# A change to a kernel

A Trainium2 kernel in raw Bass. Each change is traced through the code before it is run; then its result is given, and at the end why.

## The inputs

From the reference program:

~~~python
kernel_name = 'mk_gnn_preln_d4_gnn_r32_900d8f'
~~~

The reference program's inputs, by name, type and shape:

~~~text
x: float32 [256, 512]
src: int32 [4352]
dst: int32 [4352]
edge_weight: float32 [4352]
L0_gnn_W: float32 [512, 512]
L0_gnn_b: float32 [512]
L0_gnn_diffusion_weights: float32 [4]
L1_gnn_Ws: float32 [8, 512, 64]
L1_gnn_Wb: float32 [8, 64]
L1_gnn_a_w: float32 [8, 128]
L1_gnn_a_b: float32 [8]
L2_gnn_W_l: float32 [512, 512]
L2_gnn_b_l: float32 [512]
L2_gnn_W_r: float32 [512, 512]
L2_gnn_gamma: float32 [512]
L2_gnn_beta: float32 [512]
L3_gnn_weight: float32 [512, 512]
~~~

## The kernel

This version passes the check below. Parts that the changes do not touch are left out, as marked.

~~~python
from contextlib import ExitStack
import concourse.bass as bass
from concourse import mybir
ALU = mybir.AluOpType
ACT = mybir.ActivationFunctionType
F32 = mybir.dt.float32
BF16 = mybir.dt.bfloat16
F32R = mybir.dt.float32r
I32 = mybir.dt.int32
P = 128
EPS = 1e-5
SLOPE = 0.2
STEEP = 4.0
NO_EDGE = -1e30
FLOOR = -1e29
TINY = 1e-30
def gnn_program(nc: bass.Bass, x, edges, edge_w, w0, ws, wl_T, wr_T, w3_T, rows, cols, out):
    N, D = x.shape
    E = edge_w.shape[0] * edge_w.shape[1]
    H, DP = 8, 64
    NT = N // P
    KT = D // P
    ET = E // P
    PAIRS = ET // 2
    CHUNKS = [(0, 1), (1, 4), (4, 9), (9, 14), (14, PAIRS)]
    HP = H // 2
    HALF = H // 2
    ZB = 4
    CGB = 0
    with ExitStack() as ctx:
        def sb(name, shape, dt=F32):
            return ctx.enter_context(nc.sbuf_tensor(name, shape, dt))
        sems = {}
        def sem(name):
            sems[name] = ctx.enter_context(nc.semaphore(name))
            return sems[name]
# ... lines 37 to 42 left out
        node_id = sb("node_id", [P, N, 2], BF16)
        src_hot = sb("src_hot", [P, PAIRS, N, 2], BF16)
        dst_hot = sb("dst_hot", [P, PAIRS, N, 2], BF16)
        src_w = [sb(f"src_w{i}", [P, PAIRS, N, 2], BF16) for i in range(3)]
        xs = [sb(f"x{i}", [P, NT, D]) for i in range(2)]
        xs = [xs[i % 2] for i in range(5)]
        hs = [sb(f"h{i}", [P, NT, D]) for i in range(2)]
        hs = [hs[i % 2] for i in range(4)]
        hT = [sb(f"hT{i}", [P, KT, N]) for i in range(2)]
        hT = [hT[i % 2] for i in range(3)]
        aggT = [sb("aggT", [P, KT, N])] * 2
        w0_s, ws_s, wl_s, wr_s, w3_s = (sb(f"w_{n}", [P, KT, D]) for n in ("l0", "l1", "l2l", "l2r", "l3"))
        rows_s = sb("rows_s", [P, rows.shape[1]])
        cols_s = sb("cols_s", [P, cols.shape[1]])
        b0_b = rows_s[:, 0:D]
# ... lines 58 to 68 left out
        prod = [sb("prod", [P, KT, D])[:, :, :], probs[:, 4:8].rearrange("p h t n -> p h (t n)")]
        prod_b = [hs[1][:, j, :] for j in range(2)]
        v_s = sb("v_s", [P, KT + 1, 2, H])
        ident_r = sb("ident_r", [16, 16], F32R)
        wx = sb("wx", [P, NT, H, DP])
        cnt = sb("cnt", [P, NT, N])
        cnt_T = sb("cnt_T", [P, NT, N])
# ... lines 76 to 92 left out
        sd = sb("sd", [P, 4, NT])
        rs = sb("rs", [P, 4, NT])
        nmr = sb("nmr", [P, 4, NT])
        hwb = aggT[0][:].rearrange("p (t j) n -> p t (j n)", t=NT)
        tu = sb("tu", [P, NT, 2, H])
        tuT = [sb(f"tuT_{part}", [16, N], F32R) for part in ("high", "low")]
        zmax = sb("zmax", [P, NT, H])
# ... lines 100 to 113 left out
        bank = [ctx.enter_context(nc.psum_tensor(f"bank{i}", [P, 512], F32)) for i in range(8)]
        def halves(b):
            return bank[b][:, :].rearrange("p (a n) -> p a n", a=2)
        MIX = 4
        BY_DVE = (3, 5, 7)
        TB = (3, 6, 7)
        for name in ("ld_edges", "ld_ew", "ld_x0", "ld_x1", "ld_w0", "ld_ws", "ld_wl", "ld_wr",
                     "ld_w3", "ld_rows", "ld_cols", "node_ids", "ident_ok", "eye_ok", "eye_w_ok", "x2_beta", "identr_ok", "prod_ok", "zero_ok",
                     "edges_ok", "ew_ok", "hot_ok", "srcw0_ok", "srcw1_ok", "srcw2_ok",
                     "counts_pe", "cnt_dve", "cnt_act", "cntT_pe", "cntT_ok", "sym_ok", "dinv_ok", "rsum_ok", "y2s_ok",
                     "poly0_ok", "prod1_pe", "poly1_ok", "prod2_pe", "poly2_ok",
                     "mask_ok", "rdeg_ok", "rdegb_pe", "cntmean_ok",
                     "h0T_pe", "h0T_act", "h0T_act2", "hw_pe", "hwb_ok", "mix_pe", "mixrelu_ok", "sum0_ok", "nmean0_ok", "sq0_ok", "rs0_ok",
                     "v_ok", "vb_ok", "h1T_pe", "h1T_act", "h1T_dve", "tu_pe", "tu_ok", "tuT_pe", "tuT_ok", "tuT_lo",
                     "ub_pe", "zmax_ok", "top_ok", "smax_ok", "shift_ok", "wx_pe", "wx_ok",
                     "relu4_ok", "t4_ok", "leaky_ok", "exp_ok", "term_ok", "termT_pe", "probs_act", "probs_dve", "att_pe", "scaled_ok", "x2_ok",
                     "h2T_pe", "h2T_act", "h2T_dve", "agg2_pe", "agg2_act", "agg2_dve", "l2_pe", "relu_ok", "bn_ok", "bnsd_ok",
                     "bnaff_ok", "y_ok", "yT_pe", "weighed_pe", "wT_ok",
                     "agg3_pe", "agg3_act", "agg3_dve", "l3_pe", "x_ok", "warm_ok", "stored", "dve_own", "act_own", "pool_own"):
            sem(name)
        for layer in range(4):
            for name in ("mv", "sd", "nmr", "h_act", "h_dve"):
                sem(f"ln{layer}_{name}")
        S = sems
        block = ctx.enter_context(nc.Block())
        @block.sync
        def _(sp):
            sp.dma_start(edges_i[:], edges).then_inc(S["ld_edges"], 16)
            sp.dma_start(ew[:], edge_w).then_inc(S["ld_ew"], 16)
            sp.dma_start(xs[0][:, 0, :], x[0:P, :]).then_inc(S["ld_x0"], 16)
            sp.dma_start(xs[0][:, 1, :], x[P:N, :]).then_inc(S["ld_x1"], 16)
            sp.dma_start(w0_s[:], w0.rearrange("(k p) n -> p k n", p=P)).then_inc(S["ld_w0"], 16)
            sp.dma_start(rows_s[:], rows.broadcast_to([P, rows.shape[1]])).then_inc(S["ld_rows"], 16)
            sp.dma_start(cols_s[:], cols).then_inc(S["ld_cols"], 16)
            for dst, src, name in ((ws_s, ws, "ld_ws"),
                                   (wr_s, wr_T, "ld_wr"), (wl_s, wl_T, "ld_wl"), (w3_s, w3_T, "ld_w3")):
                sp.dma_start(dst[:], src.rearrange("(k p) n -> p k n", p=P)).then_inc(S[name], 16)
            for t in range(NT):
                sp.wait_ge(S["x_ok"], t + 1)
                sp.dma_start(out[t * P:(t + 1) * P, :], xs[4][:, t, :]).then_inc(S["stored"], 16)
            sp.wait_ge(S["stored"], 16 * NT)
        @block.gpsimd
        def _(pool):
            nc.gpsimd.memset(eps_s[:], EPS).then_inc(S["zero_ok"], 1)
            nc.gpsimd.iota(node_id[:], pattern=[[1, N], [0, 2]], base=0, channel_multiplier=0,
                           allow_small_or_imprecise_dtypes=True).then_inc(S["node_ids"], 1)
            nc.gpsimd.memset(ident[:], 0.0).then_inc(S["pool_own"], 1)
            nc.gpsimd.memset(eye[:], 0.0).then_inc(S["pool_own"], 1)
            pool.wait_ge(S["pool_own"], 2)
            pool.wait_ge(S["ld_ew"], 16)
            nc.gpsimd.tensor_copy(ew_part[:, 0, :], ew[:]).then_inc(S["ew_ok"], 1)
            pool.wait_ge(S["ew_ok"], 1)
            nc.gpsimd.tensor_tensor(ew_rest[:, 0, :], ew[:], ew_part[:, 0, :], ALU.subtract).then_inc(S["pool_own"], 1)
            pool.wait_ge(S["pool_own"], 3)
            nc.gpsimd.tensor_copy(ew_part[:, 1, :], ew_rest[:, 0, :]).then_inc(S["ew_ok"], 1)
            pool.wait_ge(S["ew_ok"], 2)
            nc.gpsimd.tensor_tensor(ew_lo32[:], ew_rest[:, 0, :], ew_part[:, 1, :], ALU.subtract).then_inc(S["ew_ok"], 1)
            pool.wait_ge(S["ew_ok"], 3)
            nc.gpsimd.affine_select(out=ident[:], in_=ident[:], compare_op=ALU.not_equal, fill=1.0, base=0,
                                    pattern=[[-1, P]], channel_multiplier=1).then_inc(S["ident_ok"], 1)
            pool.wait_ge(S["ident_ok"], 1)
            nc.gpsimd.affine_select(out=eye[:], in_=eye[:], compare_op=ALU.not_equal, fill=1.0, base=0,
                                    pattern=[[P, NT], [-1, N]], channel_multiplier=1).then_inc(S["eye_ok"], 1)
            pool.wait_ge(S["eye_ok"], 1)
            def middle_part(c):
                a, b = CHUNKS[c]
                pool.wait_ge(S["hot_ok"], 2 * c + 2)
                nc.gpsimd.tensor_tensor(
                    src_w[1][:, a:b], src_hot[:, a:b],
                    ew_part[:, 1, 2 * a:2 * b].rearrange("p (g i) -> p g i", i=2).unsqueeze(2).broadcast_to([P, b - a, N, 2]),
                    ALU.mult).then_inc(S["srcw1_ok"], 1)
                pool.wait_ge(S["srcw1_ok"], c + 1)
            def score_products(j):
                nc.gpsimd.tensor_tensor(prod[j], ws_s[:], a_b[:, j].unsqueeze(1).broadcast_to([P, KT, D]), ALU.mult
                                        ).then_inc(S["prod_ok"], 1)
                pool.wait_ge(S["prod_ok"], 2 * j + 1)
                nc.gpsimd.tensor_tensor(prod_b[j], wb_b, a_b[:, j], ALU.mult).then_inc(S["prod_ok"], 1)
                pool.wait_ge(S["prod_ok"], 2 * j + 2)
            for c in range(3):
                middle_part(c)
            pool.wait_ge(S["ld_rows"], 16)
            pool.wait_ge(S["ld_ws"], 16)
            score_products(0)
            score_products(1)
            middle_part(3)
            middle_part(4)
            for h in range(H):
                pool.wait_ge(S["relu4_ok"], h + 1)
                nc.gpsimd.tensor_tensor(term[h % ZB], term[h % ZB], z_s[h % ZB], ALU.add).then_inc(S["leaky_ok"], 1)
                pool.wait_ge(S["leaky_ok"], h + 1)
            for t, name in enumerate(("ln2_h_act", "ln2_h_dve")):
                pool.wait_ge(S[name], 1)
                if t:
                    pool.wait_ge(S["x2_beta"], t)
                nc.gpsimd.tensor_tensor(xs[2][:, t, :], xs[2][:, t, :], beta_b, ALU.add).then_inc(S["x2_beta"], 1)
        @block.scalar
        def _(act):
            def layernorm_act(layer):
                act.wait_ge(S[f"ln{layer}_mv"], NT)
                nc.scalar.activation(sd[:, layer, :], bmv[:, layer, :, 1], ACT.Sqrt, bias=eps_s[:, 0:1]).then_inc(S[f"ln{layer}_sd"], 1)
                act.wait_ge(S[f"ln{layer}_nmr"], 1)
                nc.scalar.activation(hs[layer][:, 0, :], xs[layer][:, 0, :], ACT.Relu, bias=nmr[:, layer, 0:1],
                                     scale=rs[:, layer, 0:1]).then_inc(S[f"ln{layer}_h_act"], 1)
            def weight_low(c):
                a, b = CHUNKS[c]
                act.wait_ge(S["hot_ok"], 2 * c + 2)
                for g in range(a, b):
                    for i in range(2):
                        last = nc.scalar.activation(src_w[2][:, g, :, i], src_hot[:, g, :, i], ACT.Copy,
                                                    scale=ew_lo32[:, 2 * g + i:2 * g + i + 1])
                last.then_inc(S["srcw2_ok"], 1)
# ... lines 225 to 240 left out
            for t, name in enumerate(("ln0_h_act", "ln0_h_dve")):
                nc.scalar.activation(hs[0][:, t, :], xs[0][:, t, :], ACT.Relu, bias=nmr[:, 0, t:t + 1],
                                     scale=rs[:, 0, t:t + 1]).then_inc(S[name], 1)
            for j in range(2):
                act.wait_ge(S["h0T_pe"], j + 1)
                nc.scalar.copy(hT[0][:, 2 * j:2 * j + 2, :], halves(4 + j)).then_inc(S["h0T_act"], 1)
            weight_low(1)
            act.wait_ge(S["counts_pe"], 2)
            nc.scalar.copy(cnt[:, 1, :], bank[1][:, 0:N]).then_inc(S["cnt_act"], 1)
            act.wait_ge(S["ld_rows"], 16)
            act.wait_ge(S["eye_ok"], 1)
            for j in (2, 1):
                nc.scalar.activation(eye_w[j], eye[:], ACT.Copy, scale=dw_b[:, j:j + 1]).then_inc(S["eye_w_ok"], 1)
            weight_low(2)
            weight_low(3)
            weight_low(4)
            act.wait_ge(S["dinv_ok"], 1)
            for t in range(NT):
                act.wait_ge(S["mix_pe"], t + 1)
                nc.scalar.activation(xs[1][:, t, :], bank[MIX + t][:], ACT.Relu, scale=dinv[:, t:t + 1]).then_inc(S["mixrelu_ok"], 1)
            layernorm_act(1)
            act.wait_ge(S["h1T_pe"], 1)
            nc.scalar.copy(hT[1][:, 0:2, :], halves(4)).then_inc(S["h1T_act"], 1)
            nc.scalar.activation(warm[:], eps_s[:], ACT.Exp).then_inc(S["warm_ok"], 1)
            act.wait_ge(S["tuT_pe"], 1)
            nc.scalar.copy(tuT[0][:], bank[3][0:16, 0:N]).then_inc(S["tuT_ok"], 1)
            def steep_side(h):
                act.wait_ge(S["zmax_ok"], NT * h + NT)
# ... lines 269 to 281 left out
            def sources_first(h):
                act.wait_ge(S["termT_pe"], h + 1)
                nc.scalar.copy(probs[:, h], halves(TB[h % len(TB)])).then_inc(S["probs_act"], 1)
            act.wait_ge(S["t4_ok"], 1)
            steep_side(0)
            steep_side(1)
            for h in range(H):
# ... lines 289 to 291 left out
                if h and h - 1 not in BY_DVE:
                    sources_first(h - 1)
            nc.scalar.activation(warm[:], eps_s[:], ACT.Sqrt).then_inc(S["warm_ok"], 1)
            layernorm_act(2)
            act.wait_ge(S["h2T_pe"], 1)
            nc.scalar.copy(hT[2][:, 0:2, :], halves(4)).then_inc(S["h2T_act"], 1)
            act.wait_ge(S["agg2_pe"], 1)
            nc.scalar.copy(aggT[0][:, 0:2, :], halves(0)).then_inc(S["agg2_act"], 1)
            for m in range(KT):
                act.wait_ge(S["l2_pe"], m + 1)
                nc.scalar.activation(r_s[:, m, :], bank[4 + m][:, 0:N], ACT.Relu,
                                     bias=cols_s[:, CGB + m:CGB + m + 1]).then_inc(S["relu_ok"], 1)
                act.wait_ge(S["bn_ok"], m + 1)
                nc.scalar.activation(bn_sd[:, m:m + 1], bn2[:, m, 1:2], ACT.Sqrt, bias=eps_s[:, 0:1]).then_inc(S["bnsd_ok"], 1)
            layernorm_act(3)
            act.wait_ge(S["weighed_pe"], 1)
            nc.scalar.copy(weighted_T[:], halves(2)).then_inc(S["wT_ok"], 1)
            act.wait_ge(S["agg3_pe"], 1)
            nc.scalar.copy(aggT[1][:, 0:2, :], halves(4)).then_inc(S["agg3_act"], 1)
        @block.vector
        def _(dve):
            own = [0]
            def then(ins):
                own[0] += 1
                ins.then_inc(S["dve_own"], 1)
                dve.wait_ge(S["dve_own"], own[0])
            def layernorm_stats(layer, ready):
                for t in range(NT):
                    ready(t)
                    then(nc.vector.bn_stats(bst[:, layer, t, :], xs[layer][:, t, :]))
                    nc.vector.bn_aggr(bmv[:, layer, t, :], bst[:, layer, t, :]).then_inc(S[f"ln{layer}_mv"], 1)
            def layernorm_apply(layer):
                dve.wait_ge(S[f"ln{layer}_sd"], 1)
                then(nc.vector.reciprocal(rs[:, layer, :], sd[:, layer, :]))
                nc.vector.scalar_tensor_tensor(out=nmr[:, layer, :], in0=bmv[:, layer, :, 0], scalar=-1.0, in1=rs[:, layer, :],
                                               op0=ALU.mult, op1=ALU.mult).then_inc(S[f"ln{layer}_nmr"], 1)
                dve.wait_ge(S[f"ln{layer}_nmr"], 1)
                then(nc.vector.tensor_scalar(hs[layer][:, 1, :], xs[layer][:, 1, :], rs[:, layer, 1:2], nmr[:, layer, 1:2],
                                             ALU.mult, ALU.add))
                nc.vector.tensor_scalar(hs[layer][:, 1, :], hs[layer][:, 1, :], 0.0, None, ALU.max).then_inc(S[f"ln{layer}_h_dve"], 1)
            def one_hot(hot, which, c):
                a, b = CHUNKS[c]
                idx = edges_bf[:, which, 2 * a:2 * b].rearrange("p (g i) -> p g i", i=2)
                nc.vector.tensor_tensor(hot[:, a:b], idx.unsqueeze(2).broadcast_to([P, b - a, N, 2]),
                                        node_id[:].unsqueeze(1).broadcast_to([P, b - a, N, 2]), ALU.is_equal).then_inc(S["hot_ok"], 1)
            def weight_high(c):
                a, b = CHUNKS[c]
                dve.wait_ge(S["hot_ok"], 2 * c + 2)
                part = ew_part[:, 0, 2 * a:2 * b].rearrange("p (g i) -> p g i", i=2)
                nc.vector.tensor_tensor(src_w[0][:, a:b], src_hot[:, a:b], part.unsqueeze(2).broadcast_to([P, b - a, N, 2]),
                                        ALU.mult).then_inc(S["srcw0_ok"], 1)
            dve.wait_ge(S["ld_edges"], 16)
            then(nc.vector.tensor_copy(edges_bf[:], edges_i[:]))
            dve.wait_ge(S["node_ids"], 1)
            for c in range(len(CHUNKS)):
                one_hot(dst_hot, 1, c)
                one_hot(src_hot, 0, c)
                if c == 2:
                    dve.wait_ge(S["ln0_sd"], 1)
                    then(nc.vector.reciprocal(rs[:, 0, :], sd[:, 0, :]))
                    nc.vector.tensor_tensor(nmr[:, 0, :], nmean0[:], rs[:, 0, :], ALU.mult).then_inc(S["ln0_nmr"], 1)
            dve.wait_ge(S["ew_ok"], 1)
            weight_high(0)
            weight_high(1)
            weight_high(2)
            def score_vectors(j):
                dve.wait_ge(S["prod_ok"], 2 * j + 2)
                nc.vector.tensor_reduce(v_s[:, 0:KT, j, :], prod[j].rearrange("p k (h d) -> p k h d", d=DP),
                                        mybir.AxisListType.X, ALU.add).then_inc(S["v_ok"], 1)
                nc.vector.tensor_reduce(v_s[:, KT, j, :], prod_b[j].rearrange("p (h d) -> p h d", d=DP),
                                        mybir.AxisListType.X, ALU.add).then_inc(S["v_ok"], 1)
            dve.wait_ge(S["counts_pe"], 1)
            nc.vector.tensor_copy(cnt[:, 0, :], bank[0][:, 0:N]).then_inc(S["cnt_dve"], 1)
            dve.wait_ge(S["cntT_pe"], 1)
            dve.wait_ge(S["cnt_dve"], 1)
# ... lines 367 to 400 left out
            for t in range(NT):
                nc.vector.scalar_tensor_tensor(out=poly[2][:, t, :], in0=eye[:, t, :], scalar=rsum_w0[:, t:t + 1], in1=halves(5)[:, t, :],
                                               op0=ALU.mult, op1=ALU.add).then_inc(S["poly2_ok"], 1)
            dve.wait_ge(S["hw_pe"], 1)
            nc.vector.tensor_tensor(hwb[:, 0, :], bank[6][:], b0_b, ALU.add).then_inc(S["hwb_ok"], 1)
            dve.wait_ge(S["hw_pe"], 2)
            nc.vector.tensor_tensor(hwb[:, 1, :], bank[7][:], b0_b, ALU.add).then_inc(S["hwb_ok"], 1)
            score_vectors(1)
            dve.wait_ge(S["v_ok"], 4)
            nc.vector.tensor_tensor(v_s[:, KT, 0, :], v_s[:, KT, 0, :], ab_b, ALU.add).then_inc(S["vb_ok"], 1)
            def residual_0(t):
                dve.wait_ge(S["mixrelu_ok"], t + 1)
                then(nc.vector.tensor_tensor(xs[1][:, t, :], xs[1][:, t, :], xs[0][:, t, :], ALU.add))
            layernorm_stats(1, residual_0)
            layernorm_apply(1)
            dve.wait_ge(S["h1T_pe"], 2)
            nc.vector.tensor_copy(hT[1][:, 2:4, :], halves(5)).then_inc(S["h1T_dve"], 1)
            weight_high(3)
            weight_high(4)
            dve.wait_ge(S["tu_pe"], 1)
            dve.wait_ge(S["vb_ok"], 1)
            nc.vector.tensor_tensor(tu[:].rearrange("p t j h -> p t (j h)"), bank[3][:, 0:32].rearrange("p (t c) -> p t c", t=NT),
                                    v_s[:, KT].rearrange("p j h -> p (j h)").unsqueeze(1).broadcast_to([P, NT, 2 * H]),
                                    ALU.add).then_inc(S["tu_ok"], 1)
            dve.wait_ge(S["cntT_ok"], 2 * NT)
            nc.vector.tensor_scalar(mask[:], cnt_T[:], 0.0, NO_EDGE, ALU.is_equal, ALU.mult).then_inc(S["mask_ok"], 1)
# ... lines 427 to 436 left out
            nc.vector.tensor_tensor(tuT[1][:], bank[3][0:16, 0:N], tuT[0][:].bitcast(F32), ALU.subtract).then_inc(S["tuT_lo"], 1)
# ... lines 438 to 467 left out
            def attention_out(half):
                hh = slice(HALF * half, HALF * half + HALF)
                dve.wait_ge(S["term_ok"], NT * HALF * (half + 1))
                then(nc.vector.tensor_scalar(den[:, :, hh], den[:, :, hh], TINY, None, ALU.max))
                then(nc.vector.reciprocal(rden[:, :, hh], den[:, :, hh]))
                cols_h = slice(half * HALF * DP, (half + 1) * HALF * DP)
                for dt in range(NT):
                    dve.wait_ge(S["att_pe"], NT * half + dt + 1)
                    nc.vector.tensor_tensor(
                        xs[2][:, dt, cols_h].rearrange("p (h d) -> p h d", d=DP), bank[dt][:, cols_h].rearrange("p (h d) -> p h d", d=DP),
                        rden[:, dt, hh].unsqueeze(2).broadcast_to([P, HALF, DP]), ALU.mult).then_inc(S["scaled_ok"], 1)
                for dt in range(NT):
                    dve.wait_ge(S["scaled_ok"], NT * half + dt + 1)
                    nc.vector.tensor_tensor(xs[2][:, dt, cols_h], xs[2][:, dt, cols_h], xs[1][:, dt, cols_h], ALU.add
                                            ).then_inc(S["x2_ok"], 1)
            dve.wait_ge(S["mask_ok"], 1)
            for h in range(2):
                for dt in range(NT):
                    masked_source(h, dt)
# ... lines 487 to 491 left out
            def sources_first(h):
                dve.wait_ge(S["termT_pe"], h + 1)
                nc.vector.tensor_copy(probs[:, h], halves(TB[h % len(TB)])).then_inc(S["probs_dve"], 1)
# ... lines 495 to 509 left out
            attention_out(1)
            layernorm_stats(2, lambda t: dve.wait_ge(S["x2_ok"], NT + t + 1))
            layernorm_apply(2)
            dve.wait_ge(S["h2T_pe"], 2)
            nc.vector.tensor_copy(hT[2][:, 2:4, :], halves(5)).then_inc(S["h2T_dve"], 1)
            dve.wait_ge(S["agg2_pe"], 2)
            nc.vector.tensor_copy(aggT[0][:, 2:4, :], halves(1)).then_inc(S["agg2_dve"], 1)
            for m in range(KT):
                dve.wait_ge(S["relu_ok"], m + 1)
                then(nc.vector.bn_stats(bn6[:, m, :], r_s[:, m, :]))
                nc.vector.bn_aggr(bn2[:, m, :], bn6[:, m, :]).then_inc(S["bn_ok"], 1)
                dve.wait_ge(S["bnsd_ok"], m + 1)
                one = slice(m, m + 1)
                then(nc.vector.reciprocal(bn_rs[:, one], bn_sd[:, one]))
# ... lines 524 to 529 left out
                then(nc.vector.tensor_tensor(xs[3][:, t, :], bank[t][:], xs[2][:, t, :], ALU.add))
            layernorm_stats(3, residual_2)
            layernorm_apply(3)
            dve.wait_ge(S["agg3_pe"], 2)
            nc.vector.tensor_copy(aggT[1][:, 2:4, :], halves(5)).then_inc(S["agg3_dve"], 1)
            for t in range(NT):
                dve.wait_ge(S["l3_pe"], t + 1)
                nc.vector.tensor_tensor(xs[4][:, t, :], bank[6 + t][:], xs[3][:, t, :], ALU.add).then_inc(S["x_ok"], 1)
        @block.tensor
        def _(pe):
            def project_1(t, a, b):
                for k in range(a, b):
                    last = nc.tensor.matmul(bank[6 + t][:], hT[1][:, k, t * P:(t + 1) * P], ws_s[:, k, :], start=(k == 0), stop=(k == KT - 1))
                if b == KT:
                    last.then_inc(S["wx_pe"], 1)
            def count_edges(c):
                pe.wait_ge(S["hot_ok"], 2 * c + 2)
                for g in range(*CHUNKS[c]):
                    for i in range(2):
                        for half in range(NT):
                            last = nc.tensor.matmul(bank[half][:, 0:N], src_hot[:, g, half * P:(half + 1) * P, i],
                                                    dst_hot[:, g, :, i], start=(g + i == 0), stop=(g == PAIRS - 1 and i == 1))
                            if g == PAIRS - 1 and i == 1:
                                last.then_inc(S["counts_pe"], 1)
            def weigh_edges(a, b):
                for e in range(a, b):
                    for c, (first, _) in enumerate(CHUNKS):
                        if e == a and 2 * CHUNKS[c][1] > a and 2 * first <= a or e == 2 * first:
                            for part in range(3):
                                pe.wait_ge(S[f"srcw{part}_ok"], c + 1)
                    for half in range(NT):
                        for part in range(3):
                            last = nc.tensor.matmul(halves(2)[:, half, :], dst_hot[:, e // 2, half * P:(half + 1) * P, e % 2],
                                                    src_w[part][:, e // 2, :, e % 2], start=(e + half + part == 0),
                                                    stop=(e == ET - 1 and part == 2), skip_group_check=True)
                if b == ET:
                    last.then_inc(S["weighed_pe"], 1)
            def transpose_h(layer, name):
                for t in range(NT):
                    pe.wait_ge(S[f"ln{layer}_" + ("h_act", "h_dve")[t]], 1)
                    for k in range(KT):
                        last = nc.tensor.transpose(halves(4 + k // 2)[:, k % 2, t * P:(t + 1) * P],
                                                   hs[layer][:, t, k * P:(k + 1) * P], ident[:])
                        if t == NT - 1 and k % 2:
                            last.then_inc(S[name], 1)
            def project_0(t, a, b):
                for k in range(a, b):
                    last = nc.tensor.matmul(bank[6 + t][:], hT[0][:, k, t * P:(t + 1) * P], w0_s[:, k, :], start=(k == 0), stop=(k == KT - 1))
                if b == KT:
                    last.then_inc(S["hw_pe"], 1)
            def row_of(bank_ap, col_of):
                for t in range(NT):
                    last = nc.tensor.matmul(bank_ap[:, t * P:(t + 1) * P], col_of(t).broadcast_to([P, P]), ident[:], start=True, stop=True)
                return last
# ... lines 584 to 588 left out
            def aggregate_T(layer, mat, banks, name):
                for k in range(KT):
                    for t in range(NT):
                        last = nc.tensor.matmul(halves(banks[k // 2])[:, k % 2, :], hs[layer][:, t, k * P:(k + 1) * P], mat[:, t, :],
                                                start=(t == 0), stop=(t == NT - 1))
                    if k % 2:
                        last.then_inc(S[name], 1)
# ... lines 596 to 626 left out
            weigh_edges(0, 8)
            transpose_h(1, "h1T_pe")
            weigh_edges(8, 10)
            pe.wait_ge(S["h1T_act"], 1)
            pe.wait_ge(S["h1T_dve"], 1)
            pe.wait_ge(S["v_ok"], 4)
            for t in range(NT):
                for k in range(KT):
                    last = nc.tensor.matmul(bank[3][:, 16 * t:16 * t + 16], hT[1][:, k, t * P:(t + 1) * P], v_s[:, k].rearrange("p j h -> p (j h)"), start=(k == 0), stop=(k == KT - 1))
            last.then_inc(S["tu_pe"], 1)
            pe.wait_ge(S["ld_ws"], 16)
            project_1(0, 0, 1)
            pe.wait_ge(S["tu_ok"], 1)
            for t in range(NT):
                last = nc.tensor.transpose(bank[3][0:16, t * P:(t + 1) * P], tu[:, t].rearrange("p j h -> p (j h)"), ident[:])
            last.then_inc(S["tuT_pe"], 1)
            project_1(0, 1, 2)
            pe.wait_ge(S["tuT_lo"], 1)
            pe.wait_ge(S["identr_ok"], 1)
            def source_rows(g):
# ... lines 647 to 697 left out
            weigh_edges(18, 25)
            transpose_h(2, "h2T_pe")
            aggregate_T(2, cnt_mean, (0, 1), "agg2_pe")
            pe.wait_ge(S["h2T_act"], 1)
            pe.wait_ge(S["h2T_dve"], 1)
            pe.wait_ge(S["ld_wr"], 16)
            pe.wait_ge(S["ld_wl"], 16)
            for m in range(KT):
                for n, (w, right) in enumerate(((wr_s, hT[2]), (wl_s, aggT[0]))):
                    if m == 0 and n == 1:
                        pe.wait_ge(S["agg2_act"], 1)
                        pe.wait_ge(S["agg2_dve"], 1)
                    for k in range(KT):
                        last = nc.tensor.matmul(bank[4 + m][:, 0:N], w[:, k, m * P:(m + 1) * P], right[:, k, :],
                                                start=(n == 0 and k == 0), stop=(n == 1 and k == KT - 1))
                last.then_inc(S["l2_pe"], 1)
            weigh_edges(25, 29)
            for m in range(KT):
# ... lines 716 to 722 left out
            pe.wait_ge(S["ln3_h_act"], 1)
            pe.wait_ge(S["ln3_h_dve"], 1)
            aggregate_T(3, weighted_T, (4, 5), "agg3_pe")
            pe.wait_ge(S["agg3_act"], 1)
            pe.wait_ge(S["ld_w3"], 16)
            for t in range(NT):
                for k in range(KT):
                    if t == 0 and k == 2:
                        pe.wait_ge(S["agg3_dve"], 1)
                    last = nc.tensor.matmul(bank[6 + t][:], aggT[1][:, k, t * P:(t + 1) * P], w3_s[:, k, :], start=(k == 0), stop=(k == KT - 1))
                last.then_inc(S["l3_pe"], 1)
def kernel(x, src, dst, edge_weight, L0_gnn_W, L0_gnn_b, L0_gnn_diffusion_weights, L1_gnn_Ws, L1_gnn_Wb, L1_gnn_a_w,
           L1_gnn_a_b, L2_gnn_W_l, L2_gnn_b_l, L2_gnn_W_r, L2_gnn_gamma, L2_gnn_beta, L3_gnn_weight):
    import numpy as np
    import concourse.bacc as bacc
    from concourse.bass_utils import run_bass_kernel_spmd
    def a(v):
        return np.asarray(v)
    p, d = 128, x.shape[1]
    ws = a(L1_gnn_Ws)
    heads = ws.shape[0]
    dp = ws.shape[2]
    cols = np.concatenate([a(L2_gnn_b_l).reshape(d // p, p).T, a(L2_gnn_gamma).reshape(d // p, p).T], axis=1)
    rows = np.concatenate([a(L0_gnn_b), a(L1_gnn_Wb).reshape(-1), a(L0_gnn_diffusion_weights), a(L1_gnn_a_b),
                           a(L2_gnn_beta), a(L1_gnn_a_w).reshape(heads, 2, dp).transpose(1, 0, 2).reshape(-1)])[None, :]
    arrays = {
        "x": a(x),
        "edges": np.stack([a(src).reshape(p, -1), a(dst).reshape(p, -1)], axis=1),
        "edge_w": a(edge_weight).reshape(p, -1),
        "w0": a(L0_gnn_W),
        "ws": ws.transpose(1, 0, 2).reshape(d, heads * dp),
        "wl_T": a(L2_gnn_W_l).T, "wr_T": a(L2_gnn_W_r).T, "w3_T": a(L3_gnn_weight).T,
        "rows": rows, "cols": cols,
    }
    arrays = {f"in_{k}": np.ascontiguousarray(v) for k, v in arrays.items()}
    nc = bacc.Bacc("TRN2", target_bir_lowering=False, num_devices=1)
    ins = [nc.dram_tensor(k, v.shape, mybir.dt.from_np(v.dtype), kind="ExternalInput").ap() for k, v in arrays.items()]
    out = nc.dram_tensor("out", x.shape, F32, kind="ExternalOutput").ap()
    gnn_program(nc, *ins, out)
    done = run_bass_kernel_spmd(nc, [arrays], core_ids=[0])
    return done.results[0]["out"]
~~~

## The check

Each version is built for the chip and then run in the instruction-level simulator with its race detector on. The run must end, and the outputs must be finite and agree with the reference within bounds. A version can fail by a data race, a semaphore race, a deadlock, NaN or inf, wrong values, a read of memory that it has not written, or a refusal by the build. The simulator fills memory that was never written with NaN and refuses most reads of bytes that still belong to an earlier tile. The race detector takes semaphore waits and drains, with what follows from them, as order. Queue order serves between TensorE's matmuls and transposes, except in the row-tile case below; on another engine it does not order a compute instruction's write after an earlier compute instruction's read, whatever the distance. It also counts as data races, when nothing orders them, two engines on one PSUM bank and 32-partition quadrant, reads included; two matmuls from different row tiles of one tiling mode into one bank and quadrant; and two Pool instructions in which different Q7 cores both read or both write the same 16 partitions, the cores being counted from each operand's start partition. A wait on an engine's compute instruction covers its earlier compute instructions. Most reads of SBUF or PSUM bytes last written under another tensor's name are refused, padding included.

## Change 1, to the kernel above

~~~diff
--- before.py
+++ after.py
@@ -26,6 +26,7 @@
     HP = H // 2
     HALF = H // 2
     ZB = 4
+    PIECES = [(0, 0, D, 6), (1, 0, D // 2, 7), (1, D // 2, D, 0)]
     CGB = 0
     with ExitStack() as ctx:
         def sb(name, shape, dt=F32):
@@ -43,15 +44,18 @@
         node_id = sb("node_id", [P, N, 2], BF16)
         src_hot = sb("src_hot", [P, PAIRS, N, 2], BF16)
         dst_hot = sb("dst_hot", [P, PAIRS, N, 2], BF16)
-        src_w = [sb(f"src_w{i}", [P, PAIRS, N, 2], BF16) for i in range(3)]
+        src_w = [src_hot] + [sb(f"src_w{i}", [P, PAIRS, N, 2], BF16) for i in (1, 2)]
         xs = [sb(f"x{i}", [P, NT, D]) for i in range(2)]
         xs = [xs[i % 2] for i in range(5)]
         hs = [sb(f"h{i}", [P, NT, D]) for i in range(2)]
         hs = [hs[i % 2] for i in range(4)]
-        hT = [sb(f"hT{i}", [P, KT, N]) for i in range(2)]
-        hT = [hT[i % 2] for i in range(3)]
-        aggT = [sb("aggT", [P, KT, N])] * 2
-        w0_s, ws_s, wl_s, wr_s, w3_s = (sb(f"w_{n}", [P, KT, D]) for n in ("l0", "l1", "l2l", "l2r", "l3"))
+        h0T = sb("h0T", [P, KT, N])
+        agg2T = sb("agg2T", [P, KT, N])
+        w0_s, ws_s, wl_s, w3_s = (sb(f"w_{n}", [P, KT, D]) for n in ("l0", "l1", "l2l", "l3"))
+        wr_s = ws_s
+        w_part = [sb(f"w_{part}", [P, KT, D], F32R) for part in ("high", "low")]
+        xT_part = [sb(f"xT_{part}", [P, KT, N], F32R) for part in ("high", "low")]
+        THREE = ((0, 0), (0, 1), (1, 0))
         rows_s = sb("rows_s", [P, rows.shape[1]])
         cols_s = sb("cols_s", [P, cols.shape[1]])
         b0_b = rows_s[:, 0:D]
@@ -69,6 +73,7 @@
         prod = [sb("prod", [P, KT, D])[:, :, :], probs[:, 4:8].rearrange("p h t n -> p h (t n)")]
         prod_b = [hs[1][:, j, :] for j in range(2)]
         v_s = sb("v_s", [P, KT + 1, 2, H])
+        v_part = [sb(f"v_{part}", [P, KT, 2 * H], F32R) for part in ("high", "low")]
         ident_r = sb("ident_r", [16, 16], F32R)
         wx = sb("wx", [P, NT, H, DP])
         cnt = sb("cnt", [P, NT, N])
@@ -93,7 +98,7 @@
         sd = sb("sd", [P, 4, NT])
         rs = sb("rs", [P, 4, NT])
         nmr = sb("nmr", [P, 4, NT])
-        hwb = aggT[0][:].rearrange("p (t j) n -> p t (j n)", t=NT)
+        hwb = agg2T[:].rearrange("p (t j) n -> p t (j n)", t=NT)
         tu = sb("tu", [P, NT, 2, H])
         tuT = [sb(f"tuT_{part}", [16, N], F32R) for part in ("high", "low")]
         zmax = sb("zmax", [P, NT, H])
@@ -119,17 +124,17 @@
         TB = (3, 6, 7)
         for name in ("ld_edges", "ld_ew", "ld_x0", "ld_x1", "ld_w0", "ld_ws", "ld_wl", "ld_wr",
                      "ld_w3", "ld_rows", "ld_cols", "node_ids", "ident_ok", "eye_ok", "eye_w_ok", "x2_beta", "identr_ok", "prod_ok", "zero_ok",
-                     "edges_ok", "ew_ok", "hot_ok", "srcw0_ok", "srcw1_ok", "srcw2_ok",
+                     "edges_ok", "ew_ok", "hot_ok", "srcw0_ok", "counted", "srcw1_ok", "srcw2_ok",
                      "counts_pe", "cnt_dve", "cnt_act", "cntT_pe", "cntT_ok", "sym_ok", "dinv_ok", "rsum_ok", "y2s_ok",
                      "poly0_ok", "prod1_pe", "poly1_ok", "prod2_pe", "poly2_ok",
                      "mask_ok", "rdeg_ok", "rdegb_pe", "cntmean_ok",
                      "h0T_pe", "h0T_act", "h0T_act2", "hw_pe", "hwb_ok", "mix_pe", "mixrelu_ok", "sum0_ok", "nmean0_ok", "sq0_ok", "rs0_ok",
-                     "v_ok", "vb_ok", "h1T_pe", "h1T_act", "h1T_dve", "tu_pe", "tu_ok", "tuT_pe", "tuT_ok", "tuT_lo",
+                     "v_ok", "vb_ok", "h1T_pe", "h1T_hi", "h1T_lo", "ws_hi", "ws_lo", "wr_hi", "wr_lo", "w3_hi", "w3_lo", "l2r_pe", "v_hi", "v_lo", "tu_pe", "tu_ok", "tuT_pe", "tuT_ok", "tuT_lo",
                      "ub_pe", "zmax_ok", "top_ok", "smax_ok", "shift_ok", "wx_pe", "wx_ok",
                      "relu4_ok", "t4_ok", "leaky_ok", "exp_ok", "term_ok", "termT_pe", "probs_act", "probs_dve", "att_pe", "scaled_ok", "x2_ok",
-                     "h2T_pe", "h2T_act", "h2T_dve", "agg2_pe", "agg2_act", "agg2_dve", "l2_pe", "relu_ok", "bn_ok", "bnsd_ok",
+                     "h2T_pe", "h2T_hi", "h2T_lo", "agg2_pe", "agg2_act", "agg2_dve", "l2_pe", "relu_ok", "bn_ok", "bnsd_ok",
                      "bnaff_ok", "y_ok", "yT_pe", "weighed_pe", "wT_ok",
-                     "agg3_pe", "agg3_act", "agg3_dve", "l3_pe", "x_ok", "warm_ok", "stored", "dve_own", "act_own", "pool_own"):
+                     "agg3_pe", "agg3_hi", "agg3_lo", "l3_pe", "x_ok", "warm_ok", "stored", "dve_own", "act_own", "pool_own"):
             sem(name)
         for layer in range(4):
             for name in ("mv", "sd", "nmr", "h_act", "h_dve"):
@@ -145,13 +150,14 @@
             sp.dma_start(w0_s[:], w0.rearrange("(k p) n -> p k n", p=P)).then_inc(S["ld_w0"], 16)
             sp.dma_start(rows_s[:], rows.broadcast_to([P, rows.shape[1]])).then_inc(S["ld_rows"], 16)
             sp.dma_start(cols_s[:], cols).then_inc(S["ld_cols"], 16)
-            for dst, src, name in ((ws_s, ws, "ld_ws"),
-                                   (wr_s, wr_T, "ld_wr"), (wl_s, wl_T, "ld_wl"), (w3_s, w3_T, "ld_w3")):
+            for dst, src, name in ((ws_s, ws, "ld_ws"), (wl_s, wl_T, "ld_wl"), (w3_s, w3_T, "ld_w3"), (wr_s, wr_T, "ld_wr")):
+                if name == "ld_wr":
+                    sp.wait_ge(S["ws_lo"], 1)
                 sp.dma_start(dst[:], src.rearrange("(k p) n -> p k n", p=P)).then_inc(S[name], 16)
-            for t in range(NT):
-                sp.wait_ge(S["x_ok"], t + 1)
-                sp.dma_start(out[t * P:(t + 1) * P, :], xs[4][:, t, :]).then_inc(S["stored"], 16)
-            sp.wait_ge(S["stored"], 16 * NT)
+            for i, (t, a, b, _) in enumerate(PIECES):
+                sp.wait_ge(S["x_ok"], i + 1)
+                sp.dma_start(out[t * P:(t + 1) * P, a:b], xs[4][:, t, a:b]).then_inc(S["stored"], 16)
+            sp.wait_ge(S["stored"], 16 * len(PIECES))
         @block.gpsimd
         def _(pool):
             nc.gpsimd.memset(eps_s[:], EPS).then_inc(S["zero_ok"], 1)
@@ -195,17 +201,24 @@
             pool.wait_ge(S["ld_ws"], 16)
             score_products(0)
             score_products(1)
+            def low_weights(raw, high_ok, low_ok):
+                pool.wait_ge(S[high_ok], 1)
+                nc.gpsimd.tensor_tensor(w_part[1][:], raw[:], w_part[0][:].bitcast(F32), ALU.subtract).then_inc(S[low_ok], 1)
+                pool.wait_ge(S[low_ok], 1)
+            low_weights(ws_s, "ws_hi", "ws_lo")
             middle_part(3)
             middle_part(4)
             for h in range(H):
                 pool.wait_ge(S["relu4_ok"], h + 1)
                 nc.gpsimd.tensor_tensor(term[h % ZB], term[h % ZB], z_s[h % ZB], ALU.add).then_inc(S["leaky_ok"], 1)
                 pool.wait_ge(S["leaky_ok"], h + 1)
+            low_weights(wr_s, "wr_hi", "wr_lo")
             for t, name in enumerate(("ln2_h_act", "ln2_h_dve")):
                 pool.wait_ge(S[name], 1)
                 if t:
                     pool.wait_ge(S["x2_beta"], t)
                 nc.gpsimd.tensor_tensor(xs[2][:, t, :], xs[2][:, t, :], beta_b, ALU.add).then_inc(S["x2_beta"], 1)
+            low_weights(w3_s, "w3_hi", "w3_lo")
         @block.scalar
         def _(act):
             def layernorm_act(layer):
@@ -241,10 +254,10 @@
             for t, name in enumerate(("ln0_h_act", "ln0_h_dve")):
                 nc.scalar.activation(hs[0][:, t, :], xs[0][:, t, :], ACT.Relu, bias=nmr[:, 0, t:t + 1],
                                      scale=rs[:, 0, t:t + 1]).then_inc(S[name], 1)
+            weight_low(1)
             for j in range(2):
                 act.wait_ge(S["h0T_pe"], j + 1)
-                nc.scalar.copy(hT[0][:, 2 * j:2 * j + 2, :], halves(4 + j)).then_inc(S["h0T_act"], 1)
-            weight_low(1)
+                nc.scalar.copy(h0T[:, 2 * j:2 * j + 2, :], halves(4 + j)).then_inc(S["h0T_act"], 1)
             act.wait_ge(S["counts_pe"], 2)
             nc.scalar.copy(cnt[:, 1, :], bank[1][:, 0:N]).then_inc(S["cnt_act"], 1)
             act.wait_ge(S["ld_rows"], 16)
@@ -253,14 +266,17 @@
                 nc.scalar.activation(eye_w[j], eye[:], ACT.Copy, scale=dw_b[:, j:j + 1]).then_inc(S["eye_w_ok"], 1)
             weight_low(2)
             weight_low(3)
+            act.wait_ge(S["ld_ws"], 16)
+            nc.scalar.copy(w_part[0][:], ws_s[:]).then_inc(S["ws_hi"], 1)
             weight_low(4)
             act.wait_ge(S["dinv_ok"], 1)
             for t in range(NT):
                 act.wait_ge(S["mix_pe"], t + 1)
                 nc.scalar.activation(xs[1][:, t, :], bank[MIX + t][:], ACT.Relu, scale=dinv[:, t:t + 1]).then_inc(S["mixrelu_ok"], 1)
             layernorm_act(1)
-            act.wait_ge(S["h1T_pe"], 1)
-            nc.scalar.copy(hT[1][:, 0:2, :], halves(4)).then_inc(S["h1T_act"], 1)
+            for j in range(2):
+                act.wait_ge(S["h1T_pe"], j + 1)
+                nc.scalar.copy(xT_part[0][:, 2 * j:2 * j + 2, :], halves(4 + j)).then_inc(S["h1T_hi"], 1)
             nc.scalar.activation(warm[:], eps_s[:], ACT.Exp).then_inc(S["warm_ok"], 1)
             act.wait_ge(S["tuT_pe"], 1)
             nc.scalar.copy(tuT[0][:], bank[3][0:16, 0:N]).then_inc(S["tuT_ok"], 1)
@@ -292,11 +308,18 @@
                 if h and h - 1 not in BY_DVE:
                     sources_first(h - 1)
             nc.scalar.activation(warm[:], eps_s[:], ACT.Sqrt).then_inc(S["warm_ok"], 1)
+            act.wait_ge(S["ld_wr"], 16)
+            act.wait_ge(S["wx_pe"], NT)
+            nc.scalar.copy(w_part[0][:], wr_s[:]).then_inc(S["wr_hi"], 1)
             layernorm_act(2)
-            act.wait_ge(S["h2T_pe"], 1)
-            nc.scalar.copy(hT[2][:, 0:2, :], halves(4)).then_inc(S["h2T_act"], 1)
+            for j in range(2):
+                act.wait_ge(S["h2T_pe"], j + 1)
+                nc.scalar.copy(xT_part[0][:, 2 * j:2 * j + 2, :], halves(4 + j)).then_inc(S["h2T_hi"], 1)
             act.wait_ge(S["agg2_pe"], 1)
-            nc.scalar.copy(aggT[0][:, 0:2, :], halves(0)).then_inc(S["agg2_act"], 1)
+            nc.scalar.copy(agg2T[:, 0:2, :], halves(0)).then_inc(S["agg2_act"], 1)
+            act.wait_ge(S["ld_w3"], 16)
+            act.wait_ge(S["l2r_pe"], 1)
+            nc.scalar.copy(w_part[0][:], w3_s[:]).then_inc(S["w3_hi"], 1)
             for m in range(KT):
                 act.wait_ge(S["l2_pe"], m + 1)
                 nc.scalar.activation(r_s[:, m, :], bank[4 + m][:, 0:N], ACT.Relu,
@@ -306,8 +329,9 @@
             layernorm_act(3)
             act.wait_ge(S["weighed_pe"], 1)
             nc.scalar.copy(weighted_T[:], halves(2)).then_inc(S["wT_ok"], 1)
-            act.wait_ge(S["agg3_pe"], 1)
-            nc.scalar.copy(aggT[1][:, 0:2, :], halves(4)).then_inc(S["agg3_act"], 1)
+            for j in range(2):
+                act.wait_ge(S["agg3_pe"], j + 1)
+                nc.scalar.copy(xT_part[0][:, 2 * j:2 * j + 2, :], halves(4 + j)).then_inc(S["agg3_hi"], 1)
         @block.vector
         def _(dve):
             own = [0]
@@ -336,7 +360,12 @@
                                         node_id[:].unsqueeze(1).broadcast_to([P, b - a, N, 2]), ALU.is_equal).then_inc(S["hot_ok"], 1)
             def weight_high(c):
                 a, b = CHUNKS[c]
-                dve.wait_ge(S["hot_ok"], 2 * c + 2)
+                if c + 1 < len(CHUNKS):
+                    dve.wait_ge(S["counted"], c + 1)
+                else:
+                    dve.wait_ge(S["counts_pe"], NT)
+                dve.wait_ge(S["srcw1_ok"], c + 1)
+                dve.wait_ge(S["srcw2_ok"], c + 1)
                 part = ew_part[:, 0, 2 * a:2 * b].rearrange("p (g i) -> p g i", i=2)
                 nc.vector.tensor_tensor(src_w[0][:, a:b], src_hot[:, a:b], part.unsqueeze(2).broadcast_to([P, b - a, N, 2]),
                                         ALU.mult).then_inc(S["srcw0_ok"], 1)
@@ -353,7 +382,6 @@
             dve.wait_ge(S["ew_ok"], 1)
             weight_high(0)
             weight_high(1)
-            weight_high(2)
             def score_vectors(j):
                 dve.wait_ge(S["prod_ok"], 2 * j + 2)
                 nc.vector.tensor_reduce(v_s[:, 0:KT, j, :], prod[j].rearrange("p k (h d) -> p k h d", d=DP),
@@ -408,15 +436,21 @@
             score_vectors(1)
             dve.wait_ge(S["v_ok"], 4)
             nc.vector.tensor_tensor(v_s[:, KT, 0, :], v_s[:, KT, 0, :], ab_b, ALU.add).then_inc(S["vb_ok"], 1)
+            v_f = v_s[:, 0:KT].rearrange("p k j h -> p k (j h)")
+            nc.vector.tensor_copy(v_part[0][:], v_f).then_inc(S["v_hi"], 1)
             def residual_0(t):
                 dve.wait_ge(S["mixrelu_ok"], t + 1)
                 then(nc.vector.tensor_tensor(xs[1][:, t, :], xs[1][:, t, :], xs[0][:, t, :], ALU.add))
             layernorm_stats(1, residual_0)
+            dve.wait_ge(S["v_hi"], 1)
+            nc.vector.tensor_tensor(v_part[1][:], v_f, v_part[0][:].bitcast(F32), ALU.subtract).then_inc(S["v_lo"], 1)
             layernorm_apply(1)
-            dve.wait_ge(S["h1T_pe"], 2)
-            nc.vector.tensor_copy(hT[1][:, 2:4, :], halves(5)).then_inc(S["h1T_dve"], 1)
+            weight_high(2)
+            for j in range(2):
+                dve.wait_ge(S["h1T_hi"], j + 1)
+                nc.vector.tensor_tensor(xT_part[1][:, 2 * j:2 * j + 2, :], halves(4 + j), xT_part[0][:, 2 * j:2 * j + 2, :].bitcast(F32),
+                                        ALU.subtract).then_inc(S["h1T_lo"], 1)
             weight_high(3)
-            weight_high(4)
             dve.wait_ge(S["tu_pe"], 1)
             dve.wait_ge(S["vb_ok"], 1)
             nc.vector.tensor_tensor(tu[:].rearrange("p t j h -> p t (j h)"), bank[3][:, 0:32].rearrange("p (t c) -> p t c", t=NT),
@@ -480,6 +514,7 @@
                     dve.wait_ge(S["scaled_ok"], NT * half + dt + 1)
                     nc.vector.tensor_tensor(xs[2][:, dt, cols_h], xs[2][:, dt, cols_h], xs[1][:, dt, cols_h], ALU.add
                                             ).then_inc(S["x2_ok"], 1)
+            weight_high(4)
             dve.wait_ge(S["mask_ok"], 1)
             for h in range(2):
                 for dt in range(NT):
@@ -510,10 +545,12 @@
             attention_out(1)
             layernorm_stats(2, lambda t: dve.wait_ge(S["x2_ok"], NT + t + 1))
             layernorm_apply(2)
-            dve.wait_ge(S["h2T_pe"], 2)
-            nc.vector.tensor_copy(hT[2][:, 2:4, :], halves(5)).then_inc(S["h2T_dve"], 1)
+            for j in range(2):
+                dve.wait_ge(S["h2T_hi"], j + 1)
+                nc.vector.tensor_tensor(xT_part[1][:, 2 * j:2 * j + 2, :], halves(4 + j), xT_part[0][:, 2 * j:2 * j + 2, :].bitcast(F32),
+                                        ALU.subtract).then_inc(S["h2T_lo"], 1)
             dve.wait_ge(S["agg2_pe"], 2)
-            nc.vector.tensor_copy(aggT[0][:, 2:4, :], halves(1)).then_inc(S["agg2_dve"], 1)
+            nc.vector.tensor_copy(agg2T[:, 2:4, :], halves(1)).then_inc(S["agg2_dve"], 1)
             for m in range(KT):
                 dve.wait_ge(S["relu_ok"], m + 1)
                 then(nc.vector.bn_stats(bn6[:, m, :], r_s[:, m, :]))
@@ -530,16 +567,20 @@
                 then(nc.vector.tensor_tensor(xs[3][:, t, :], bank[t][:], xs[2][:, t, :], ALU.add))
             layernorm_stats(3, residual_2)
             layernorm_apply(3)
-            dve.wait_ge(S["agg3_pe"], 2)
-            nc.vector.tensor_copy(aggT[1][:, 2:4, :], halves(5)).then_inc(S["agg3_dve"], 1)
-            for t in range(NT):
-                dve.wait_ge(S["l3_pe"], t + 1)
-                nc.vector.tensor_tensor(xs[4][:, t, :], bank[6 + t][:], xs[3][:, t, :], ALU.add).then_inc(S["x_ok"], 1)
+            for j in range(2):
+                dve.wait_ge(S["agg3_hi"], j + 1)
+                nc.vector.tensor_tensor(xT_part[1][:, 2 * j:2 * j + 2, :], halves(4 + j), xT_part[0][:, 2 * j:2 * j + 2, :].bitcast(F32),
+                                        ALU.subtract).then_inc(S["agg3_lo"], 1)
+            for i, (t, a, b, out_bank) in enumerate(PIECES):
+                dve.wait_ge(S["l3_pe"], i + 1)
+                nc.vector.tensor_tensor(xs[4][:, t, a:b], bank[out_bank][:, a:b], xs[3][:, t, a:b], ALU.add).then_inc(S["x_ok"], 1)
         @block.tensor
         def _(pe):
             def project_1(t, a, b):
                 for k in range(a, b):
-                    last = nc.tensor.matmul(bank[6 + t][:], hT[1][:, k, t * P:(t + 1) * P], ws_s[:, k, :], start=(k == 0), stop=(k == KT - 1))
+                    for i, (x_part, part) in enumerate(THREE):
+                        last = nc.tensor.matmul(bank[6 + t][:], xT_part[x_part][:, k, t * P:(t + 1) * P], w_part[part][:, k, :],
+                                                start=(k + i == 0), stop=(k == KT - 1 and i == 2))
                 if b == KT:
                     last.then_inc(S["wx_pe"], 1)
             def count_edges(c):
@@ -551,6 +592,8 @@
                                                     dst_hot[:, g, :, i], start=(g + i == 0), stop=(g == PAIRS - 1 and i == 1))
                             if g == PAIRS - 1 and i == 1:
                                 last.then_inc(S["counts_pe"], 1)
+                            elif g == CHUNKS[c][1] - 1 and i == 1 and half == NT - 1:
+                                last.then_inc(S["counted"], 1)
             def weigh_edges(a, b):
                 for e in range(a, b):
                     for c, (first, _) in enumerate(CHUNKS):
@@ -574,7 +617,7 @@
                             last.then_inc(S[name], 1)
             def project_0(t, a, b):
                 for k in range(a, b):
-                    last = nc.tensor.matmul(bank[6 + t][:], hT[0][:, k, t * P:(t + 1) * P], w0_s[:, k, :], start=(k == 0), stop=(k == KT - 1))
+                    last = nc.tensor.matmul(bank[6 + t][:], h0T[:, k, t * P:(t + 1) * P], w0_s[:, k, :], start=(k == 0), stop=(k == KT - 1))
                 if b == KT:
                     last.then_inc(S["hw_pe"], 1)
             def row_of(bank_ap, col_of):
@@ -627,14 +670,17 @@
             weigh_edges(0, 8)
             transpose_h(1, "h1T_pe")
             weigh_edges(8, 10)
-            pe.wait_ge(S["h1T_act"], 1)
-            pe.wait_ge(S["h1T_dve"], 1)
-            pe.wait_ge(S["v_ok"], 4)
+            pe.wait_ge(S["h1T_hi"], 2)
+            pe.wait_ge(S["h1T_lo"], 2)
+            pe.wait_ge(S["v_lo"], 1)
             for t in range(NT):
                 for k in range(KT):
-                    last = nc.tensor.matmul(bank[3][:, 16 * t:16 * t + 16], hT[1][:, k, t * P:(t + 1) * P], v_s[:, k].rearrange("p j h -> p (j h)"), start=(k == 0), stop=(k == KT - 1))
+                    for i, (x_part, part) in enumerate(THREE):
+                        last = nc.tensor.matmul(bank[3][:, 16 * t:16 * t + 16], xT_part[x_part][:, k, t * P:(t + 1) * P], v_part[part][:, k],
+                                                start=(k + i == 0), stop=(k == KT - 1 and i == 2))
             last.then_inc(S["tu_pe"], 1)
-            pe.wait_ge(S["ld_ws"], 16)
+            pe.wait_ge(S["ws_hi"], 1)
+            pe.wait_ge(S["ws_lo"], 1)
             project_1(0, 0, 1)
             pe.wait_ge(S["tu_ok"], 1)
             for t in range(NT):
@@ -698,18 +744,22 @@
             weigh_edges(18, 25)
             transpose_h(2, "h2T_pe")
             aggregate_T(2, cnt_mean, (0, 1), "agg2_pe")
-            pe.wait_ge(S["h2T_act"], 1)
-            pe.wait_ge(S["h2T_dve"], 1)
-            pe.wait_ge(S["ld_wr"], 16)
+            pe.wait_ge(S["h2T_hi"], 2)
+            pe.wait_ge(S["h2T_lo"], 2)
+            pe.wait_ge(S["wr_hi"], 1)
+            pe.wait_ge(S["wr_lo"], 1)
+            for m in range(KT):
+                for k in range(KT):
+                    for i, (x_part, part) in enumerate(THREE):
+                        last = nc.tensor.matmul(bank[4 + m][:, 0:N], w_part[part][:, k, m * P:(m + 1) * P], xT_part[x_part][:, k, :],
+                                                start=(k + i == 0), stop=False)
+            last.then_inc(S["l2r_pe"], 1)
+            pe.wait_ge(S["agg2_act"], 1)
+            pe.wait_ge(S["agg2_dve"], 1)
             pe.wait_ge(S["ld_wl"], 16)
             for m in range(KT):
-                for n, (w, right) in enumerate(((wr_s, hT[2]), (wl_s, aggT[0]))):
-                    if m == 0 and n == 1:
-                        pe.wait_ge(S["agg2_act"], 1)
-                        pe.wait_ge(S["agg2_dve"], 1)
-                    for k in range(KT):
-                        last = nc.tensor.matmul(bank[4 + m][:, 0:N], w[:, k, m * P:(m + 1) * P], right[:, k, :],
-                                                start=(n == 0 and k == 0), stop=(n == 1 and k == KT - 1))
+                for k in range(KT):
+                    last = nc.tensor.matmul(bank[4 + m][:, 0:N], wl_s[:, k, m * P:(m + 1) * P], agg2T[:, k, :], start=False, stop=(k == KT - 1))
                 last.then_inc(S["l2_pe"], 1)
             weigh_edges(25, 29)
             for m in range(KT):
@@ -723,13 +773,16 @@
             pe.wait_ge(S["ln3_h_act"], 1)
             pe.wait_ge(S["ln3_h_dve"], 1)
             aggregate_T(3, weighted_T, (4, 5), "agg3_pe")
-            pe.wait_ge(S["agg3_act"], 1)
-            pe.wait_ge(S["ld_w3"], 16)
-            for t in range(NT):
+            pe.wait_ge(S["w3_hi"], 1)
+            pe.wait_ge(S["w3_lo"], 1)
+            for t, a, b, out_bank in PIECES:
                 for k in range(KT):
-                    if t == 0 and k == 2:
-                        pe.wait_ge(S["agg3_dve"], 1)
-                    last = nc.tensor.matmul(bank[6 + t][:], aggT[1][:, k, t * P:(t + 1) * P], w3_s[:, k, :], start=(k == 0), stop=(k == KT - 1))
+                    if t == 0 and k % 2 == 0:
+                        pe.wait_ge(S["agg3_hi"], k // 2 + 1)
+                        pe.wait_ge(S["agg3_lo"], k // 2 + 1)
+                    for i, (x_part, part) in enumerate(THREE):
+                        last = nc.tensor.matmul(bank[out_bank][:, a:b], xT_part[x_part][:, k, t * P:(t + 1) * P], w_part[part][:, k, a:b],
+                                                start=(k + i == 0), stop=(k == KT - 1 and i == 2))
                 last.then_inc(S["l3_pe"], 1)
 def kernel(x, src, dst, edge_weight, L0_gnn_W, L0_gnn_b, L0_gnn_diffusion_weights, L1_gnn_Ws, L1_gnn_Wb, L1_gnn_a_w,
            L1_gnn_a_b, L2_gnn_W_l, L2_gnn_b_l, L2_gnn_W_r, L2_gnn_gamma, L2_gnn_beta, L3_gnn_weight):
~~~

### Trace

1. Hunks in order:
   - `PIECES` names three output pieces on banks 6, 7 and 0.
   - `src_w[0]` becomes `src_hot`. `hT` and `aggT` give way to `h0T`, `agg2T` and `xT_part`. `wr_s` becomes `ws_s`. `w_part` and `v_part` are new F32R pairs.
   - `hwb` views `agg2T`. Semaphores `counted`, `*_hi`, `*_lo` and `l2r_pe` are new.
   - SP loads wr last, behind `ws_lo`, and stores three pieces.
   - Pool gains three `low_weights`.
   - ACT moves `weight_low(1)` and adds three copies into `w_part[0]` and the high copies of the transposes.
   - DVE: `weight_high` waits change and calls 2 and 4 move. It adds the v split, the low parts and output pieces.
   - PE: three-product loops for the projections, tu, the right half of layer 2, and layer 3. `count_edges` increments `counted`.

2. Space. `weigh_edges(25, 29)` and four-bank transposes fit N=256, D=512, PAIRS=17. Removed per partition: src_w0 17408, hT 8192, aggT 4096, wr 8192, in total 37888 bytes. Added: h0T 4096, agg2T 4096, w_part 16384, xT_part 8192, v_part 512, in total 33280. The total shrinks.

3. Does the in-place write to `src_hot` meet its readers in order? `weight_high(0)` waits `counted` 1, `srcw1_ok` 1 and `srcw2_ok` 1. `counted` fires for c=0 at g=0, i=1, half=1, and for c=3 at g=13. For c=4, g=16 takes the `counts_pe` branch, and the DVE waits `counts_pe` 2. Pool and ACT readers carry the other two counts. The removed `hot_ok` wait follows from `middle_part`, which waits `2 * c + 2` before incrementing `srcw1_ok`. The PE reads the weighted chunk only after `srcw0_ok` c+1. All printed readers are covered. Whether a buffer in the omitted declarations is a view of `src_hot` cannot be seen.

4. Can these waits form a cycle early? `weight_high(1)` needs `srcw2_ok` 2. ACT now issues `weight_low(1)` before waiting `h0T_pe`, and it needs only `hot_ok` 4, incremented before any `weight_high`. The call for chunk 0 lies in omitted ACT lines, ahead of this one by the count of five. Its ln0 input `ln0_nmr` is produced inside the DVE one-hot loop, also earlier. `counted` 2 comes from omitted PE calls, whose printed waits are on `hot_ok`. The DVE then waits `counts_pe`. No printed line closes a cycle.

5. Middle: the PE runs `weigh_edges(8, 10)`, which at e=8 waits all parts at 3. The DVE's `weight_high(2)` stands before its wait on `h1T_hi`, and its inputs come from Pool `middle_part(2)` and ACT `weight_low(2)`, both earlier. `weight_high(3)` waits `srcw1_ok` 4, behind Pool's `low_weights(ws_s, ...)`, which waits `ws_hi`. ACT increments that right after `weight_low(3)`, before `dinv_ok`. The PE's tu matmuls need only `h1T_hi` 2, `h1T_lo` 2 and `v_lo` 1, so `tu_pe` follows. `weight_high(4)` waits on 5, 5 and `counts_pe` 2. Pool's `middle_part(4)` precedes the head loop, and chunk 4 starts at edge 28, first needed in `weigh_edges(25, 29)`. No cycle.

6. Banks for the hi/lo copies. `transpose_h` increments at t=1, k=1 (bank 4 done) and k=3 (bank 5 done). ACT reads bank 4, increments `h1T_hi` to 1, then reads bank 5. The DVE reads bank 4 after 1 and bank 5 after 2, so the two never share a bank. The same holds for h2T and agg3. In layer 2, the PE writes banks 4 to 7 after `h2T_lo` 2.

7. Is `ws_s` overwritten too soon by wr? SP waits `ws_lo` 1. That Pool instruction waited `ws_hi`, covering ACT's read, and Pool waited `prod_ok` 4 earlier, covering both score products. The PE no longer reads `ws_s` in a printed line. The tensor name is the same, so the later read is of that name's bytes; ACT waits `ld_wr` 16.

8. `w_part` reuse. The second write to part 0 waits `ld_wr`, which follows Pool's first low subtraction, and `wx_pe` 2, which follows all projection matmuls. Pool writes part 1 after `wr_hi`, hence after `wx_pe`. The third write to part 0 waits `l2r_pe`; the PE had waited `wr_lo`, so Pool's second read is covered too. Pool's third write follows `w3_hi`. Pool's w3 read is behind ACT's `ld_w3` wait.

9. `xT_part` reuse. ACT's h2 high copy follows its `wx_pe` wait, and the PE had waited `h1T_lo` 2, covering the DVE's read of part 0. DVE's part 1 write waits `h2T_hi`, which inherits `wx_pe`. The agg3 high copy follows ACT's `l2r_pe` wait, behind PE's `h2T_lo` 2. The agg3 low write waits `agg3_hi`. All ordered.

10. Does the later sequence deadlock? Pool: `wr_lo`, `x2_beta`, `w3_lo`. ACT gives `wr_hi` before `layernorm_act(2)`, and gives `agg2_act` before waiting `l2r_pe`. The PE's right half needs h2 and wr parts only, then increments `l2r_pe`, and only then waits `agg2_act` and `agg2_dve`. The DVE's `agg2_dve` follows `h2T_lo` with no wait on the w3 work. The chain progresses.

11. Accumulation. `start=(k + i == 0)` is true only for k=0, i=0. In the tu group each t finishes before the next start. In layer 2 four groups stay open in banks 4, 5, 6 and 7, one per bank. The Trainium skill states that a start clears bits only in its own 2 KiB bank, so the second loop with `start=False` adds to the first. Each product in `THREE` pairs high-high, high-low and low-high, so only low-low is dropped, a small error.

12. Operand legality. Every F32R matmul has both operands F32R, each written through an F32R output by a copy or subtraction. Pool's subtractions touch SBUF only. DVE low parts have one PSUM input and one SBUF input. `v_part` copy shapes are [P, 4, 16] on both sides. `v_lo` waits `v_hi`, and `v_hi` follows the wait `v_ok` 4; the `ab_b` addition touches row KT only.

13. Final pieces. Piece 0 fills bank 6 columns 0:512, piece 1 bank 7 columns 0:256, piece 2 bank 0 columns 256:512. `residual_2` reads banks 0 and 1 before ln3 (its wait is omitted), and the PE has waited `ln3_h_dve`. DVE reads one bank while the PE writes the next. SP waits `x_ok` 1, 2, 3 and finally `stored` 48. The pieces tile the output exactly. Part waits at t=0, k=0 and 2 are 1 and 2, and later pieces inherit them.

14. Weighing. No certain or possible fault is found in printed lines. The riskiest new access is the in-place DVE multiply on `src_hot`, closed by `dve.wait_ge(S["counted"], c + 1)` with the two `srcw` waits. The residual risk lies in omitted declarations and the omitted PE order. The forecast is a pass.

Verdict before the run: it passes the check (chance of passing: 83 in 100).

### Result

The version passed the check.

## Why change 1 passed

A near version failed with a data race:

~~~text
PsumBankConflict: PSUM bank conflict (core 0): DVE READ(bank7) and the earlier PE WRITE(bank7) both use PSUM bank 7, partitions 0-31, and nothing orders them: the earlier instruction is PE instruction #576 and engine DVE is only synchronized with PE instructions through #564.
Prior Instruction I-1390 :  PE Matmult out=[dt.float32@bank7_set+256:[[512, 128], [1, 256]]] in=[dt.float32r@w_high_set+1792:[[2048, 128], [1, 256]], dt.float32r@xT_low_set+896:[[1024, 128], [1, 128]]] start_tensor_calc=False stop_tensor_calc=True tile_size=(128, 128) tile_position=(0, 0)  update:S[l3_pe]++1
[cut]
~~~

From that version to this one:

~~~diff
--- before.py
+++ after.py
@@ -27,5 +27,5 @@
     HALF = H // 2
     ZB = 4
-    PIECES = [(0, 0, D), (1, 0, D // 2), (1, D // 2, D)]
+    PIECES = [(0, 0, D, 6), (1, 0, D // 2, 7), (1, D // 2, D, 0)]
     CGB = 0
     with ExitStack() as ctx:
@@ -155,5 +155,5 @@
                     sp.wait_ge(S["ws_lo"], 1)
                 sp.dma_start(dst[:], src.rearrange("(k p) n -> p k n", p=P)).then_inc(S[name], 16)
-            for i, (t, a, b) in enumerate(PIECES):
+            for i, (t, a, b, _) in enumerate(PIECES):
                 sp.wait_ge(S["x_ok"], i + 1)
                 sp.dma_start(out[t * P:(t + 1) * P, a:b], xs[4][:, t, a:b]).then_inc(S["stored"], 16)
@@ -572,7 +572,7 @@
                 nc.vector.tensor_tensor(xT_part[1][:, 2 * j:2 * j + 2, :], halves(4 + j), xT_part[0][:, 2 * j:2 * j + 2, :].bitcast(F32),
                                         ALU.subtract).then_inc(S["agg3_lo"], 1)
-            for i, (t, a, b) in enumerate(PIECES):
+            for i, (t, a, b, out_bank) in enumerate(PIECES):
                 dve.wait_ge(S["l3_pe"], i + 1)
-                nc.vector.tensor_tensor(xs[4][:, t, a:b], bank[6 + t][:, a:b], xs[3][:, t, a:b], ALU.add).then_inc(S["x_ok"], 1)
+                nc.vector.tensor_tensor(xs[4][:, t, a:b], bank[out_bank][:, a:b], xs[3][:, t, a:b], ALU.add).then_inc(S["x_ok"], 1)
         @block.tensor
         def _(pe):
@@ -776,5 +776,5 @@
             pe.wait_ge(S["w3_hi"], 1)
             pe.wait_ge(S["w3_lo"], 1)
-            for t, a, b in PIECES:
+            for t, a, b, out_bank in PIECES:
                 for k in range(KT):
                     if t == 0 and k % 2 == 0:
@@ -782,5 +782,5 @@
                         pe.wait_ge(S["agg3_lo"], k // 2 + 1)
                     for i, (x_part, part) in enumerate(THREE):
-                        last = nc.tensor.matmul(bank[6 + t][:, a:b], xT_part[x_part][:, k, t * P:(t + 1) * P], w_part[part][:, k, a:b],
+                        last = nc.tensor.matmul(bank[out_bank][:, a:b], xT_part[x_part][:, k, t * P:(t + 1) * P], w_part[part][:, k, a:b],
                                                 start=(k + i == 0), stop=(k == KT - 1 and i == 2))
                 last.then_inc(S["l3_pe"], 1)
~~~

The easiest place to break is the output tail, where the t = 1 result is cut into two column halves so that the DVE can add the first while PE computes the second. `PIECES = [(0, 0, D, 6), (1, 0, D // 2, 7), (1, D // 2, D, 0)]` keeps them apart: the DVE reads bank 7 while PE writes bank 0.

In the near version both sides used `bank[6 + t]`, so both t = 1 pieces were in bank 7. The DVE's second read waits for `l3_pe` 2, and the message says it is synchronized through PE #564. The third piece has 4 × 3 = 12 matmuls, which reach #576, the named write at `bank7_set+256` that increments `l3_pe`. The columns are disjoint, but the bank and partitions are shared.

The deciding rule comes from the message and the Trainium skill's PSUM page: two engines on one bank and quadrant need an order, even at disjoint columns. The skill says that the chip raises a collision error and can return wrong data.

Reusing bank 0 is safe: `residual_2` reads `bank[t][:]` on the DVE before `layernorm_apply(3)`, and PE waits for `ln3_h_dve` before these matmuls.

The trace in hindsight. The forecast was right. Step 13 decided it: it assigned banks 6, 7 and 0, said the DVE "reads one bank while the PE writes the next", and covered the reuse of bank 0 through `ln3_h_dve`. Step 14 ranked the `src_hot` overwrite as riskiest; the near run shows that the bank choice also mattered.

Two phrases are false. Step 12 says that "DVE low parts have one PSUM input and one SBUF input": that holds for the `xT_part[1]` subtractions, but the `v_part[1]` subtraction reads `v_f` and `v_part[0]`, both in SBUF, which is legal too. The other is in step 2: "four-bank transposes". `halves(4 + k // 2)` with k = 0 to 3 uses two banks, 4 and 5. The byte sums 37888 and 33280 recount correctly.

Steps 3, 4, 8 and 13 rested partly on left-out lines: possible views of `src_hot`, the chunk 0 calls, the remaining projection calls and the wait in `residual_2`. The pass settles those doubts for the simulator only.

To carry over. When an output is cut into column pieces so that one engine drains a piece while TensorE computes the next, check that consecutive pieces use different PSUM banks, and that every earlier reader of a reused bank is ordered before its new writes.
